# A change to a kernel

A Trainium2 kernel in raw Bass. Each change is traced through the code before it is run; then its result is given, and at the end why.

## The inputs

From the reference program:

~~~python
kernel_name = 'mk_xattn_seq_d4_seqx_r4_0c6d8c'
~~~

The reference program's inputs, by name, type and shape:

~~~text
x: float32 [2, 1024, 256]
ctx_1024: float32 [2, 77, 256]
mask_1xS2_bf0: bool [1, 77]
L0_xattn_norm1_scale: float32 [256]
L0_xattn_norm2_scale: float32 [256]
L0_xattn_Wq: float32 [256, 256]
L0_xattn_bq: float32 [256]
L0_xattn_Wk: float32 [256, 256]
L0_xattn_bk: float32 [256]
L0_xattn_Wv: float32 [256, 256]
L0_xattn_bv: float32 [256]
L0_xattn_Wz: float32 [256, 256]
L0_xattn_bz: float32 [256]
L0_xattn_Wgz: float32 [256, 256]
L0_xattn_bgz: float32 [256]
L0_xattn_Wgh: float32 [256, 256]
L0_xattn_bgh: float32 [256]
L0_xattn_Wg1: float32 [256, 64]
L0_xattn_bg1: float32 [64]
L0_xattn_Wg2: float32 [64, 256]
L0_xattn_bg2: float32 [256]
L0_xattn_Wgc1: float32 [256, 64]
L0_xattn_bgc1: float32 [64]
L0_xattn_Wgc2: float32 [64, 256]
L0_xattn_bgc2: float32 [256]
L0_xattn_Awq: float32 [256, 256]
L0_xattn_abq: float32 [256]
L0_xattn_Awk: float32 [256, 256]
L0_xattn_abk: float32 [256]
L0_xattn_Awv: float32 [256, 256]
L0_xattn_abv: float32 [256]
L0_xattn_Awo: float32 [256, 256]
L0_xattn_abo: float32 [256]
L0_xattn_Wf1: float32 [256, 1024]
L0_xattn_bf1: float32 [1024]
L0_xattn_Wf2: float32 [1024, 256]
L0_xattn_bf2: float32 [256]
L1_xattn_norm1_w: float32 [256]
L1_xattn_norm1_b: float32 [256]
L1_xattn_norm2_w: float32 [256]
L1_xattn_norm2_b: float32 [256]
L1_xattn_norm3_w: float32 [256]
L1_xattn_norm3_b: float32 [256]
L1_xattn_gamma1: float32 [256]
L1_xattn_gamma2: float32 [256]
L1_xattn_fc1_w: float32 [4, 256]
L1_xattn_fc1_b: float32 [4]
L1_xattn_fc2_w: float32 [256, 4]
L1_xattn_fc2_b: float32 [256]
L2_xattn_Wq: float32 [256, 256]
L2_xattn_bq: float32 [256]
L2_xattn_Wk: float32 [256, 256]
L2_xattn_bk: float32 [256]
L2_xattn_Wv: float32 [256, 256]
L2_xattn_bv: float32 [256]
L2_xattn_Wo: float32 [256, 256]
L2_xattn_ln_gamma: float32 [256]
L2_xattn_ln_beta: float32 [256]
L3_xattn_m_norm_w: float32 [256]
L3_xattn_in_proj_w: float32 [256, 1288]
L3_xattn_conv_w: float32 [768, 4]
L3_xattn_conv_b: float32 [768]
L3_xattn_dt_bias: float32 [8]
L3_xattn_A_log: float32 [8]
L3_xattn_D_skip: float32 [8]
L3_xattn_gnorm_w: float32 [512]
L3_xattn_out_proj_w: float32 [512, 256]
L3_xattn_ca_ln_w: float32 [256]
L3_xattn_ca_ln_b: float32 [256]
L3_xattn_Wq: float32 [256, 256]
L3_xattn_Wk: float32 [256, 256]
L3_xattn_Wv: float32 [256, 256]
L3_xattn_Wo: float32 [256, 256]
~~~

## The kernel

This version passes the check below. Parts that the changes do not touch are left out, as marked.

~~~python
# ... lines 1 to 3 stand in the diff
from concourse import mybir
F32 = mybir.dt.float32
BF16 = mybir.dt.bfloat16
I32 = mybir.dt.int32
U8 = mybir.dt.uint8
ALU = mybir.AluOpType
ACT = mybir.ActivationFunctionType
AX = mybir.AxisListType
P = 128
B, S, D, M = 2, 1024, 256, 77
DC = D // P
T = 512
J = S // T
SUB = T // P
# ... lines 18 to 27 left out
    vec, at = {}, 0
# ... lines 29 to 51 left out
CONST = {"ident": (0, 128), "mean": (128, 256), "last": (256, 384),
         "future": (396, 524), "ones": (524, 652), "steep": (390, 391), "eps6": (652, 653), "eps5": (653, 654), "neg": (660, 661), "sel": (661, 665), "half": (665, 667), "head": (667, 675), "row": (675, 678), "same": (678, 806), "copy": (806, 934), "pick": (934, 938), "unit": (938, 942), "later": (942, 943), "first": (943, 944)}
NCONST = 944
NPARTS = 6
def constants():
# ... lines 57 to 60 left out
    put("ident", np.eye(P))
# ... lines 62 to 75 left out
    put("half", (p[:, None] // 16 % 2 == np.arange(2)) * 16 ** -0.5)
# ... lines 77 to 84 left out
    put("first", r < 12)
# ... lines 86 to 93 left out
def xattn_stack_kernel(nc, xT, ctxT, mask, maskc, vecs, m0, m1, m2, rows6, consts, outT):
    vcol, nvec, mats, sizes = layout()
    with ExitStack() as ctx:
# ... lines 97 to 99 left out
        SHARED = (
            (("count", 1), ("q3b_mm", 1), ("sel_mm", J)),
# ... lines 102 to 109 left out
            (("g", 8 * (SWEEPS_BF + SWEEPS_F + 1)), ("dme0", 8)),
            (("z", 4 * J), ("dme1", 8)),
            (("zg", 4 * J), ("ldt", 1), ("dtx0", 8)),
            (("okc", 4), ("dtx1", 8)),
            (("dd", 4), ("dm0", 8)),
# ... lines 115 to 132 stand in the diff
            (("b1_pn", B * J), ("x41", J)),
            (("d_ln", 2 * B), ("ef0", 2 * J)),
            (("d_r", 2 * B), ("ef1", 2 * J)),
            (("b1_ex", B * J), ("xs0", J)),
            (("b1_pt", B * J), ("xs1", J)),
# ... lines 138 to 141 left out
        before, home = {}, {}
# ... lines 143 to 148 left out
        for names in STARTED.values():
# ... lines 150 to 154 left out
        def sem(name):
            name = home.get(name, name)
            if name not in sems:
                sems[name] = ctx.enter_context(nc.semaphore(name))
            return sems[name]
        def after(name, n):
            return sem(name), n + before.get(name, 0)
        X = sb("X", [P, DC, B, S])
# ... lines 163 to 173 left out
        IR = sb("IR", [P, B * J, SUB])
# ... lines 175 to 177 left out
        ps = ctx.enter_context(nc.psum_tensor("ps", [P, 8, 512], F32))
        def cn(name, rows=P):
            return CN[0:rows, CONST[name][0]:CONST[name][1]]
# ... lines 181 to 249 left out
        MXP = [VB[:, b * 1024:b * 1024 + T].rearrange("p (s n) -> p s n", s=SUB) for b in range(B)]
# ... lines 251 to 256 left out
        KEPT = sb("KEPT", [P, DC * B * M + 2 * D + 2 * P + B * 32])
        NXS = KEPT[:, 0:DC * B * M].rearrange("p (c n) -> p c n", c=DC)
        ECA, ECB = (KEPT[:, DC * B * M + k * D:DC * B * M + (k + 1) * D] for k in range(2))
# ... lines 260 to 277 left out
        UTK = c4r.take(SUB, P)
        USR = c4r.take(B, S)
        YSR = c4r.take(B, S)
        MN = c4r.take(B, SUB * J)
        assert c4r.at <= lower
        PE1 = [PX[n][:, 0:8 * T] for n in range(2)]
# ... lines 284 to 296 stand in the diff
        PT1 = [a[0:M, 0, :] for a in XC1]
        c7 = Carver(0)
        XBW = XBC * (T + TAPS - 1)
        xb = [c7.take(XBW) for _ in range(B)]
# ... lines 301 to 326 left out
        XT, WX, SE, YT = ([xb[b][:, k:k + 512] for b in range(B)] for k in (1024, 1536, 2048, 2560))
        LAM, ETR, DTR, LR = (ef[0][:, k * T:(k + 1) * T] for k in range(4))
        WR, RR = (ef[1][:, k * T:(k + 1) * T] for k in range(2))
        WM, EEN = (VB[:, k * T:(k + 1) * T].rearrange("p (s n) -> p s n", s=SUB) for k in range(2))
# ... lines 331 to 346 left out
        class Chain:
# ... lines 348 to 357 left out
            def turn(self):
# ... lines 359 to 363 left out
        def mm(out, lhsT, rhs, first=True, last=True):
            return nc.tensor.matmul(out, lhsT, rhs, start=first, stop=last)
# ... lines 366 to 373 left out
        def bc(a, n, axis):
            a = a.unsqueeze(axis)
            shape = list(a.shape)
            shape[axis] = n
            return a.broadcast_to(shape)
# ... lines 379 to 384 left out
        def rows(q):
            return slice(32 * q, 32 * q + 32)
# ... lines 387 to 425 left out
        def norm_dve(dve, p, j, src, rt, out, mean, xc=None, sq=None, units=BS, at=bank, between=None, then=None):
            if mean:
                for b in units:
                    nc.vector.tensor_tensor(sq[b][:, 0, :], src(b)[:, 0], src(b)[:, 1], ALU.add).then_inc(sem("norm_sum"), 1)
                for b in units:
                    dve.wait_ge(*after("norm_mean", CENTRED[p] + n2(j, b)))
                    nc.vector.tensor_tensor(xc[b], src(b), bc(at(b, 0), DC, 1), ALU.subtract).then_inc(sem("norm_xc"), 1)
# ... lines 433 to 437 left out
            for b in units:
                dve.wait_ge(*after("norm_rt", NORMS[p] + n2(j, b)))
                nc.vector.tensor_tensor(out(b), xc[b] if mean else src(b), bc(rt[b], DC, 1), ALU.mult).then_inc(sem("norm_xn"), 1)
# ... lines 441 to 453 left out
        def prep_act(act, p):
            act.wait_ge(*after("kv_vp", LAYER[p] + 1))
            if PARTS[p] == 1:
                nc.scalar.activation(VS[:, 0, :, :].rearrange("m b n -> m (b n)"), ps[0:M, V_BANK[p], :], ACT.Copy).then_inc(sem("kv_vs"), 1)
                return
            act.wait_ge(*after("vz", 1))
            for k in range(2):
                half = slice(16 * k, 16 * k + 16)
# ... lines 462 to 464 left out
        def prep_dve(dve, p, bias):
            for g in range(2):
                keys = ps[:, K_BANK[p] + g, 0:B * M]
                dve.wait_ge(*after("kv_kp", 2 * LAYER[p] + g + 1))
                if p == "a3":
                    nc.vector.scalar_tensor_tensor(out=KF[:, 0, g, :, :], in0=keys.rearrange("p (b m) -> p b m", b=B), scalar=32 ** -0.5,
                                                   in1=bc(KEEP[:, :], B, 1), op0=ALU.mult, op1=ALU.mult).then_inc(sem("kv_kb"), 1)
                for k in range(PARTS[p]) if p != "a3" else ():
                    nc.vector.tensor_scalar(KF[:, k, g, :, :].rearrange("p b m -> p (b m)"), keys, v(bias, g),
                                            32 ** -0.5 if PARTS[p] == 1 else cn("half")[:, k:k + 1], ALU.add, ALU.mult).then_inc(sem("kv_kb"), 1)
# ... lines 475 to 511 left out
                    last = nc.tensor.transpose(bank(b, 0)[:, s * P:(s + 1) * P], MXP[b][:, s, :], cn("ident"))
# ... lines 513 to 563 left out
        def maxima_dve(dve, p, j, second=None):
            for i, (g, k) in enumerate(key_sets(p)):
                for b in BS:
# ... lines 567 to 570 left out
                    nc.vector.tensor_reduce(where[:, :, :, i] if PARTS[p] == 1 else where[:, :, 2 * k:2 * k + 2, 2 * g:2 * g + 2],
                                            ps[:, 4 * b:4 * b + 4, 0:HALF].rearrange("p r (s m) -> p r s m", m=M), AX.X, ALU.max, negate=True).then_inc(sem("att_mx"), 1)
# ... lines 573 to 597 left out
        def mamba_order():
            for j in range(J):
# ... lines 600 to 623 left out
                for s in range(SUB):
# ... lines 625 to 634 left out
        def xs(b, j):
            return X[:, :, b, tj(j)]
        @block.sync
        def _(sp):
# ... lines 639 to 654 left out
            with sp.Fori(0, J) as j:
                for b in BS:
                    sp.wait_ge(*after("y", n2(j, b)))
                    sp.dma_start(outT[:, :, b, tj(j)], X[:, :, b, tj(j)]).then_inc(sem("st"), 16)
            sp.wait_ge(*after("st", 16 * B * J))
        @block.gpsimd
        def _(pool):
            nc.gpsimd.dma_start(X[:, :, :, :].rearrange("p c b s -> p (c b s)"), xT).then_inc(sem("ld_x"), 16)
# ... lines 663 to 671 left out
            def shares(q):
                pool.wait_ge(*after("b1_ri", q + 1))
                pr = PR[q % B][q // B][:, 0:4, 0:M]
                nc.gpsimd.tensor_tensor(pr, pr, bc(RS[:, q % B, q // B, 0:4], M, 2), ALU.mult).then_inc(sem("b1_pn"), 1)
# ... lines 676 to 678 left out
            nc.gpsimd.memset(MX4.rearrange("p t n -> p (t n)"), 0.0).then_inc(sem("mz"), 1)
# ... lines 680 to 682 left out
            for k in range(2):
                nc.gpsimd.memset(ONE2[:, k, 16 * k:16 * k + 16], 1.0).then_inc(sem("oz"), 1)
            for q in UNITS[B:]:
                shares(q)
            for mo in range(DC):
# ... lines 688 to 694 stand in the diff
                nc.gpsimd.memset(STATE[b], 0.0).then_inc(sem("m0"), 1)
            h3 = lambda a: a.rearrange("p (h n) -> p h n", h=HM)
            for piece, b, j, s in mamba_order():
                if piece == "s1":
                    q = B * j + b
                    pool.wait_ge(*after(of("dtx", b), 4 * j + s + 1))
                    nc.gpsimd.tensor_tensor(h3(WX[b]), h3(XT[b]), bc(WM[:, s, 32 * q:32 * q + HM], PD, 2), ALU.mult).then_inc(sem(of("wx", b)), 1)
            for b in BS:
                pool.wait_ge(*after(of("y7", b), SUB * J))
            nc.gpsimd.memset(VB[:, 0:B * 1024], 0.0).then_inc(sem("mz"), 1)
        @block.tensor
        def _(pe):
            pe.wait_ge(*after("ld_cn", 16))
            def spare(to, n):
                mm(ps[:, to, 0:n], cn("ident"), CN[:, 0:n])
            for n in range(3):
                spare(0, T)
# ... lines 712 to 722 left out
            for c in range(DC):
                last = nc.tensor.transpose(ps[:, 6, c * P:(c + 1) * P], F6C[:, c * P:(c + 1) * P], cn("ident"))
            last.then_inc(sem("s_mm"), 1)
            pe.wait_ge(*after("e6", 1))
            for c in range(DC):
                last = nc.tensor.transpose(ps[:, 7, c * P:(c + 1) * P], E6[:, c * P:(c + 1) * P], cn("ident"))
# ... lines 729 to 733 left out
            for n in range(2):
                spare(3, T)
            wk_, wz = w("WkT", 2), w("WzT", 2)
            for j in range(J):
                for b in BS:
# ... lines 739 to 753 left out
                    for t, to in ((FT6, 6), (ET6, 7)):
                        for c in range(DC):
                            last = mm(ps[:, to, 0:P], t[:, c, :], t[:, c, :], c == 0, c == DC - 1)
# ... lines 757 to 783 left out
                for b in BS:
                    pe.wait_ge(*after("gg", n2(j, b)))
                    for k, (lo, mo, to) in enumerate(((0, 0, 3), (0, 1, 1), (64, 0, 0), (64, 1, 2))):
                        if k == 2:
                            pe.wait_ge(*after("zg", nk(j, 4, 2 * b + 1)))
                        mm(bank(b, to), WA[lo:lo + 64, mats["Wg2c"][1] + mo * P:mats["Wg2c"][1] + (mo + 1) * P], GG[b][lo:lo + 64, :]).then_inc(sem("gam_mm"), 1)
# ... lines 790 to 832 left out
            def counted():
                pe.wait_ge(*after("okc", 2 * B))
                mm(ps[0:1, 1, T - 8:T - 4], cn("ones")[:, 0:1], OKC[:, :]).then_inc(sem("count"), 1)
# ... lines 836 to 892 left out
            def scores1(q, at):
                b, span = part_of(q)
# ... lines 895 to 905 left out
                    last = nc.tensor.transpose(at[0:M, s * P:(s + 1) * P], PR[q % B][q // B][:, s, 0:M], cn("ident"))
                last.then_inc(sem("b1_tr"), 1)
            def mlp(j):
                items = MLP[j]
                for i in range(len(items) + 1):
                    for b in BS:
                        at = bank(b, i % 2)
                        if i >= 2 and i < len(items):
                            read = items[i - 2]
# ... lines 915 to 922 left out
                            else:
                                pe.wait_ge(*after("ff", nk(j, 16, 2 * read + b)))
# ... lines 925 to 964 left out
            for n in range(2):
                spare(0, T)
# ... lines 967 to 972 left out
            spare(3, T)
            spare(3, 256)
# ... lines 975 to 980 left out
            spare(3, 256)
# ... lines 982 to 984 left out
            spare(1, T)
            spare(1, T)
            spare(1, 192)
            for q in UNITS[B:]:
                turned1(q, bank1(q, 1))
            for q in UNITS:
                pe.wait_ge(*after("b1_pt", q + 1))
                last = mm(ps[rows(q), 0, :], NF[0:M, q % B, :], PT1[q])
# ... lines 993 to 1001 left out
            spare(2, 256)
            pe.wait_ge(*after("u5", 1))
            mm(ps[:, 3, :], G6, U5).then_inc(sem("wu_mm"), 1)
            spare(2, 448)
            pe.wait_ge(*after("wu", 1))
            mm(ps[:, 4, :], cn("same"), WU).then_inc(sem("var_mm"), 1)
            def linear(mo, to):
                for q in UNITS:
                    last = mm(ps[:, to + q, :], ECA[rows(q), mo * P:(mo + 1) * P], U5[rows(q)])
                last.then_inc(sem("e_mm"), 1)
            spare(2, 384)
            pe.wait_ge(*after("v_ln", 1))
            linear(0, 4)
            spare(2, 256)
            pe.wait_ge(*after("q3c", 1))
            pe.wait_ge(*after("u6", 1))
            for s in range(SUB):
                last = nc.tensor.transpose(ps[:, 1, s * P:(s + 1) * P], U6[:, s * P:(s + 1) * P], cn("ident"))
            last.then_inc(sem("ut_mm"), 1)
            spare(2, 448)
            pe.wait_ge(*after("ut", 1))
            for q in UNITS:
                mm(ps[:, q, :], cn("copy")[rows(q)], U6[rows(q)]).then_inc(sem("rep_mm"), 1)
            pe.wait_ge(*after("xev", 1))
# ... lines 1026 to 1062 stand in the diff
                    k = 4 * i + g
                    last = mm(ps[rows(g), KEEPS[n], :], UTK[:, g, 32 * (B * i + b):32 * (B * i + b) + 32], PE1[n % 2][:, k * T:(k + 1) * T], i == 0, i == 1)
                last.then_inc(sem("o6_mm"), 1)
            def den(n):
                pe.wait_ge(*after("o6c", n + 1))
                mm(ps[:, KEEPS[n], :], cn("row")[:, 1:2].broadcast_to([P, P]), O6[n]).then_inc(sem("den_mm"), 1)
            def output(n):
                pe.wait_ge(*after("oo", n + 1))
# ... lines 1071 to 1132 stand in the diff
            queries2(0, [0])
            den(3)
            pe.wait_ge(*after("x2", 6))
            queries2(0, [1])
            output(3)
            pe.wait_ge(*after("x2", 4 * B))
# ... lines 1139 to 1145 left out
            def first_squares(g):
                for b in BS:
# ... lines 1148 to 1150 left out
                    else:
                        pe.wait_ge(*after("ra_sqs", b + 1))
                        mm(bank(0, 2 + b), cn("mean"), SQA[b][:, 0, :]).then_inc(sem("ra_ms"), 1)
# ... lines 1154 to 1173 left out
            for piece, b, j, s in mamba_order():
# ... lines 1175 to 1177 left out
                if piece == "in":
# ... lines 1179 to 1181 left out
                    elif k == 0 and b == 0:
                        pe.wait_ge(*after("ra_xn", 1))
                    elif k == 0:
                        pe.wait_ge(*after("ra_xn", 2))
# ... lines 1186 to 1228 left out
                elif piece == "rows":
# ... lines 1230 to 1232 left out
                    pe.wait_ge(sem("rows"), 1)
                    pe.wait_ge(*after(of("iev", 1), 6))
                    for k in range(SUB):
                        last = nc.tensor.transpose(ps[:, 6, k * P:(k + 1) * P], LR[:, k * P:(k + 1) * P], cn("ident"))
# ... lines 1237 to 1239 left out
                        last = nc.tensor.transpose(ps[:, 5, k * P:(k + 1) * P], WR[:, k * P:(k + 1) * P], cn("ident"))
                    last.then_inc(sem("rows_mm"), 1)
                    pe.wait_ge(sem("ltm"), 1)
                    mm(ps[:, 7, :], cn("last"), RN[0]).then_inc(sem("een_mm"), 1)
                elif piece == "sel":
                    pe.wait_ge(sem("lparts"), 1)
                    pe.wait_ge(sem("ld_sel"), 16)
                    if j:
                        pe.wait_ge(*after(of("y7", 0), SUB * j))
# ... lines 1249 to 1295 left out
                        last = nc.tensor.transpose(bank(b, 0)[:, c * P:(c + 1) * P], CV[b][:, c, sub], cn("ident"))
                    last.then_inc(sem(of("xt_mm", b)), 1)
                    nc.tensor.transpose(bank(b, 1)[:, 0:P], CV[b][:, 4, sub], cn("ident"))
# ... lines 1299 to 1324 left out
                elif piece == "out":
                    pe.wait_ge(*after(of("y7", b), SUB * j + SUB))
# ... lines 1327 to 1373 left out
        def _(act):
            act.wait_ge(*after("ld_cn", 16))
            act.wait_ge(*after("ld_vec", 16))
            def squares1(q):
                b, span = part_of(q)
                nc.scalar.activation(SQR1[q], X[:, :, b, span], ACT.Square).then_inc(sem("norm_sq"), 1)
# ... lines 1380 to 1394 left out
            for t, k in ((FT6, 6), (ET6, 7)):
                act.wait_ge(*after("s_mm", k - 5))
                nc.scalar.activation(t, ps[:, k, 0:DC * P].rearrange("p (c n) -> p c n", c=DC), ACT.Copy).then_inc(sem("ft6"), 1)
# ... lines 1398 to 1400 left out
            nc.scalar.activation(GS, ps[:, 7, 0:P], ACT.Copy, scale=D ** -0.5).then_inc(sem("g6"), 1)
# ... lines 1402 to 1405 left out
            for j in range(J):
# ... lines 1407 to 1414 left out
                for b in BS:
                    act.wait_ge(*after("z", nk(j, 4, 2 * b + 1)))
                    nc.scalar.activation(Z16[:, :, b, tj(j)], Z[:, :, b, tj(j)], ACT.Copy).then_inc(sem("z16"), 1)
# ... lines 1418 to 1427 left out
                for b in BS:
                    for k, (dst, bias, to) in enumerate(((GB[b][:, 0], v("bg2", 0), 3), (GB[b][:, 1], v("bg2", 1), 1),
                                                         (SQ[b][:, 0], v("bgc2", 0), 0), (SQ[b][:, 1], v("bgc2", 1), 2))):
                        act.wait_ge(*after("gam_mm", nk(j, 8, 4 * b + k)))
                        nc.scalar.activation(dst, bank(b, to), ACT.Sigmoid, bias=bias).then_inc(sem("gam"), 1)
# ... lines 1433 to 1439 left out
            def gates(j, to=UG, between=None):
                for q in range(2 * B):
# ... lines 1442 to 1444 left out
                    for mo in range(DC):
                        act.wait_ge(*after("hm", nk(j, 8, 2 * q + mo)))
                        act.wait_ge(*after("h", nk(j, 8, 4 + 2 * q + mo)))
                        nc.scalar.activation(to[b][mo], bank(b, 2 * jj + mo), ACT.Sigmoid).then_inc(sem("g"), 1)
# ... lines 1449 to 1475 left out
            for n, (b, mo) in enumerate(AHEAD):
                act.wait_ge(*after("vx_mm", n + 1))
                act.wait_ge(*after("h", 8 * (SWEEPS_BF + SWEEPS_F + 1) + 6 + 2 * b))
                nc.scalar.activation(VX[b][:, mo, :], bank(b, mo), ACT.Copy).then_inc(sem("vx"), 1)
# ... lines 1480 to 1502 left out
            def weighted(q):
                b, span = part_of(q)
                act.wait_ge(*after("norm_xn", NORMS["l1"] + q + 1))
                for c in range(DC):
                    nc.scalar.activation(X[:, c, b, span], XC1[q][:, c, :], ACT.Identity, bias=v("l1b2", c), scale=v("l1w2", c)).then_inc(sem("f"), 1)
# ... lines 1508 to 1511 left out
            def turned1(q, at):
                act.wait_ge(*after("b1_tr", q + 1))
                nc.scalar.activation(PT1[q], at[0:M, :], ACT.Copy).then_inc(sem("b1_pt"), 1)
            def mlp(j):
                for i, item in enumerate(MLP[j]):
                    if item in ("square", "scores"):
                        nc.scalar.preload_act_table_set("natural_log_exp_and_others")
                    for b in BS:
# ... lines 1520 to 1526 left out
                        elif item == "turned":
# ... lines 1528 to 1546 left out
            for q in UNITS[B:]:
                b, span = part_of(q)
                act.wait_ge(*after("norm_xn", NORMS["l1"] + q + 1))
                nc.scalar.activation(X[:, 0, b, span], XC1[q][:, 0, :], ACT.Identity, bias=v("l1b2", 0), scale=v("l1w2", 0)).then_inc(sem("f"), 1)
# ... lines 1551 to 1555 left out
            act.wait_ge(*after("h4_mm", 1))
            nc.scalar.activation(U5, ps[:, 0, :], ACT.Gelu, bias=v("fc1b")).then_inc(sem("h4"), 1)
            nc.scalar.preload_act_table_set("natural_log_exp_and_others")
            nc.scalar.activation(cb("A"), v("alog"), ACT.Exp).then_inc(sem("expa"), 1)
            act.wait_ge(*after("var_mm", 1))
            nc.scalar.activation(VR, ps[:, 4, :], ACT.Ln, bias=cn("eps5")).then_inc(sem("v_ln"), 1)
            act.wait_ge(*after("v_ln", 1))
            nc.scalar.activation(VR, VR, ACT.Exp, scale=-0.5).then_inc(sem("v_r"), 1)
            def linear(mo):
                act.wait_ge(*after("e_mm", mo + 1))
                nc.scalar.activation(XE[mo], ps[:, 4:8, :].rearrange("p q n -> p (q n)"), ACT.Copy).then_inc(sem("xev"), 1)
            linear(0)
            act.wait_ge(*after("ut_mm", 1))
            nc.scalar.activation(UTK.rearrange("p s n -> p (s n)"), ps[:, 1, :], ACT.Copy).then_inc(sem("ut"), 1)
            for q in UNITS[:B]:
                b, span = part_of(q)
                act.wait_ge(*after("rep_mm", q + 1))
                nc.scalar.activation(USR[:, b, span], ps[:, q, :], ACT.Copy).then_inc(sem("us"), 1)
            for q in UNITS[B:]:
                b, span = part_of(q)
                act.wait_ge(*after("rep_mm", B * J + q + 1))
# ... lines 1577 to 1584 stand in the diff
                nc.scalar.activation(RD[n], ps[:, KEEPS[n], :], ACT.Ln).then_inc(sem("d_ln"), 1)
                act.wait_ge(*after("d_ln", n + 1))
                nc.scalar.activation(RD[n], RD[n], ACT.Exp, scale=-1.0).then_inc(sem("d_r"), 1)
            for n in range(2 * B):
                if n == 1:
# ... lines 1590 to 1598 stand in the diff
                for b in BS:
                    for mo in range(DC):
                        act.wait_ge(*after("q2_mm", nk(j, 4, 2 * b + mo)))
                        if j == 0 and b and mo:
                            act.wait_ge(*after("x2_mm", 4 * B))
                        nc.scalar.activation(QS[b][:, mo, :], bank(b, 2 * j + mo), ACT.Identity, bias=v("bq2", mo)).then_inc(sem("att_q"), 1)
            def first_roots(g, b):
                for u in BS:
# ... lines 1607 to 1612 left out
                    elif b == 0:
                        act.wait_ge(*after("ra_ms", u + 1))
# ... lines 1615 to 1625 left out
            for piece, b, j, s in mamba_order():
                n = 4 * j + s
                if piece == "in":
# ... lines 1629 to 1640 left out
                    nc.scalar.activation(XB[b][:, k, TAPS - 1:], inbank(b, j, k), ACT.Copy)
# ... lines 1642 to 1652 left out
                elif piece == "sq":
                    act.wait_ge(*after("x3", 4 * J))
                    for u in BS:
                        nc.scalar.activation(SQ7[u], X[:, :, u, T:2 * T], ACT.Square).then_inc(sem("norm_sq"), 1)
# ... lines 1657 to 1667 left out
                elif piece == "rows":
                    prep_act(act, "a3")
                    act.wait_ge(sem("rows_mm"), 1)
                    nc.scalar.activation(RN[0], ps[:, 6, :], ACT.Copy).then_inc(sem("ltm"), 1)
# ... lines 1672 to 1675 left out
                elif piece == "sel":
# ... lines 1677 to 1679 left out
                    nc.scalar.activation(AE[j], ps[:, 3, :], ACT.Identity, bias=cn("first"), scale=cn("later")).then_inc(sem("ab"), 1)
# ... lines 1681 to 1700 left out
                elif piece == "s1":
# ... lines 1702 to 1711 left out
                    nc.scalar.activation(XT[b], bank(b, 0), ACT.Copy).then_inc(sem(of("dtx", b)), 1)
                    act.wait_ge(*after(of("g7_mm", b), n + 1))
                    nc.scalar.activation(BT[b], bank(b, 1)[:, 0:P], ACT.Copy).then_inc(sem(of("bt", b)), 1)
# ... lines 1715 to 1719 left out
                elif piece == "out":
                    act.wait_ge(*after(of("y7", b), SUB * j + SUB))
# ... lines 1722 to 1748 left out
        def _(dve):
# ... lines 1750 to 1757 left out
            TT(CXC, CX[:, :, :], bc(ps[:, 4, 0:B * M], DC, 1), ALU.subtract).then_inc(sem("cn_xc"), 1)
# ... lines 1759 to 1761 left out
            def normed1(q):
                b, span = part_of(q)
                dve.wait_ge(*after("norm_rt", NORMS["r1"] + q + 1))
                TT(XN[:, :, b, span], X[:, :, b, span], bc(RTR1[q], DC, 1), ALU.mult).then_inc(sem("norm_xn"), 1)
# ... lines 1766 to 1845 left out
            def sweep(j, dst, gate=lambda q: UGB[q % B], opg=OPG, z=Z, aa=AAB, gz=GZB, between=None, last=False):
                for q in range(2 * B + 1):
                    if q == 2 and between:
                        between()
                    if q >= 1:
                        jj, b = (q - 1) // B, (q - 1) % B
                        span = slice(1, T + 1)
# ... lines 1853 to 1855 left out
                        half = slice(jj * T, (jj + 1) * T)
# ... lines 1857 to 1859 left out
                        for mo in range(DC):
                            first = dst[:, mo, b, 0, T * jj:T * jj + 1]
                            nc.vector.tensor_tensor_scan(dst[:, mo, b, jj, span], aa[b][:, mo, :], gz[b][:, mo, :],
                                                         first, ALU.mult, ALU.add).then_inc(sem("h"), 1)
# ... lines 1864 to 1877 left out
            def counted():
                dve.wait_ge(*after("count", 1))
# ... lines 1880 to 1905 left out
            def added0(j):
                for b in BS:
                    for mo in range(DC):
                        xd = X[:, mo, b, tj(j)]
# ... lines 1910 to 1916 left out
            def normed0(j):
                if j == 0:
                    dve.wait_ge(*after("wf1", 2))
                for b in BS:
                    dve.wait_ge(*after("norm_rt", NORMS["r2"] + n2(j, b)))
                    TT(XCM[j][b], xs(b, j), bc(RTB[b], DC, 1), ALU.mult).then_inc(sem("norm_xn"), 1)
            def mlp_added(j):
                for b in BS:
                    dve.wait_ge(*after("f2_mm", n2(j, b)))
                    for mo in range(DC):
                        xd = X[:, mo, b, tj(j)]
                        ins = STT(out=xd, in0=bank(b, 2 + mo), scalar=v("bf2", mo), in1=xd, op0=ALU.add, op1=ALU.add)
                    ins.then_inc(sem("x1"), 1)
            def weighted1(q):
                b, span = part_of(q)
                dve.wait_ge(*after("norm_xn", NORMS["l1"] + q + 1))
                TS(X[:, 1, b, span], XC1[q][:, 1, :], v("l1w2", 1), v("l1b2", 1), ALU.mult, ALU.add).then_inc(sem("fd"), 1)
            def context1(units, at, between=None, then=None):
                dve.wait_ge(*after("x1", units[-1] + 1))
                norm_dve(dve, "l1", 0, lambda q: X[:, :, part_of(q)[0], part_of(q)[1]], RT1, lambda q: XC1[q], True, XC1, SQ1, units, at("mean"), between, then)
                for q in units:
# ... lines 1938 to 1940 left out
                    ch.link(nc.vector.tensor_reduce(MX[:, b, k, 0:4], sc, AX.X, ALU.max, negate=True))
                    TT(PR[b][k][:, 0:4, 0:M], sc, bc(MX[:, b, k, 0:4], M, 2), ALU.add).then_inc(sem("b1_sh"), 1)
                for q in units:
                    dve.wait_ge(*after("b1_ex", q + 1))
                    b, k = q % B, q // B
                    ch.link(nc.vector.tensor_reduce(RS[:, b, k, 0:4], PR[b][k][:, 0:4, 0:M], AX.X, ALU.add))
                    nc.vector.reciprocal(RS[:, b, k, 0:4], RS[:, b, k, 0:4]).then_inc(sem("b1_ri"), 1)
            def ahead_added(*at):
                if at in ((), (0, 1)):
                    for n, (b, mo) in enumerate(AHEAD):
                        dve.wait_ge(*after("vx", n + 1))
                        xd = X[:, mo, b, tj(0)]
                        ins = TT(xd, xd, VX[b][:, mo, :], ALU.add)
# ... lines 1954 to 1965 left out
            TS(NEG3[:, :].rearrange("p (h m) -> p h m", h=4), bc(KEEP[:, :], 4, 1), cn("neg"), None, ALU.mult)
# ... lines 1967 to 1990 left out
            for q in UNITS[B:]:
                b, span = part_of(q)
                dve.wait_ge(*after("rep_mm", q + 1))
                nc.vector.tensor_copy(USR[:, b, span], ps[:, q, :]).then_inc(sem("us"), 1)
            for q in UNITS[:B]:
                b, span = part_of(q)
                dve.wait_ge(*after("rep_mm", B * J + q + 1))
                TS(YSR[:, b, span], ps[:, 4 + q, :], cn("row")[:, 2:3], None, ALU.add).then_inc(sem("ys"), 1)
            for c in range(4):
                TS(w("Wout", 4)[:, c, :], w("Wout", 4)[:, c, :], v("gnw", c), None, ALU.mult)
            def maxima(i, at):
                dve.wait_ge(*after("p1", i + 1))
                nc.vector.tensor_reduce(MN[:, 0, 2 * i:2 * i + 2], ps[:, at:at + 4, :].rearrange("p (t k) n -> p t (k n)", t=2), AX.X, ALU.max,
# ... lines 2004 to 2021 stand in the diff
            def scaled(n):
                dve.wait_ge(*after("d_r", n + 1))
                dve.wait_ge(*after("o6c", n + 1))
                TT(O6[n], O6[n], RD[n], ALU.mult).then_inc(sem("oo"), 1)
            def added(n):
                b, half = n // 2, n % 2
# ... lines 2028 to 2047 stand in the diff
            kept(2)
            added(1)
            scaled(2)
            added(2)
            kept(3)
            scaled(3)
            added(3)
            dve.wait_ge(*after("x2", 4 * B))
            dve.wait_ge(*after("mz", 3))
            def added2(j):
                for b in BS:
                    for mo in range(DC):
                        xd = X[:, mo, b, tj(j)]
                        dve.wait_ge(*after("o2_mm", nk(j, 4, 2 * b + mo)))
                        STT(out=xd, in0=bank(b, mo), scalar=cb("xb2", mo), in1=xd, op0=ALU.add, op1=ALU.add).then_inc(sem("o2"), 1)
                dve.wait_ge(*after("o2", nk(j, 4, 3)))
            def weighted2(j):
                for b in BS:
                    dve.wait_ge(*after("norm_xn", NORMS["x3"] + n2(j, b)))
                    for c in range(DC):
                        TS(X[:, c, b, tj(j)], XC[b][:, c, :], v("lg2", c), v("lb2", c), ALU.mult, ALU.add).then_inc(sem("x3"), 1)
# ... lines 2069 to 2072 left out
            def first_normed():
                for b in BS:
                    dve.wait_ge(*after("norm_rt", NORMS["x3"] + b + 1))
                    TT(XC[b], XC[b], bc(RT2[b], DC, 1), ALU.mult).then_inc(sem("norm_xn"), 1)
                weighted2(0)
                dve.wait_ge(*after("x3", 4))
                for b in BS:
                    ins = TT(SQA[b], X[:, :, b, 0:T], X[:, :, b, 0:T], ALU.mult)
# ... lines 2081 to 2089 left out
            for b in BS:
                TT(SQ2[b][:, 0, :], X[:, 0, b, tj(0)], X[:, 1, b, tj(0)], ALU.add).then_inc(sem("norm_sum"), 1)
            for b in BS:
                dve.wait_ge(*after("norm_mean", CENTRED["x3"] + b + 1))
                TT(XC[b], xs(b, 0), bc(bank(b, 0), DC, 1), ALU.subtract).then_inc(sem("norm_xc"), 1)
            attn_dve(dve, "a2", 1, first_sums, None, first_normed)
            for b in BS:
                dve.wait_ge(*after("ra_rt", b + 1))
                TT(XN3[b], X[:, :, b, 0:T], bc(RTA[b], DC, 1), ALU.mult).then_inc(sem("ra_xn"), 1)
# ... lines 2099 to 2101 left out
            TS(IDB, cn("ident"), 1.0, None, ALU.mult)
# ... lines 2103 to 2106 left out
            def conv(b, j, first):
                dve.wait_ge(*after(of("iev", b), 10 * j + first + 2))
                if first == 4 and j == 0:
# ... lines 2110 to 2118 left out
            def sums3(j):
                for u in BS:
                    TT(SQL[u][:, 0, :], X[:, 0, u, tj(j)], X[:, 1, u, tj(j)], ALU.add).then_inc(sem("norm_sum"), 1)
            def centred3(j):
                for u in BS:
                    dve.wait_ge(*after("norm_mean", CENTRED["l3"] + n2(j, u)))
                    TT(XL[u], xs(u, j), bc(bank(0, 2 + u), DC, 1), ALU.subtract).then_inc(sem("norm_xc"), 1)
# ... lines 2126 to 2132 left out
            def scaled3(j):
                for u in BS:
                    dve.wait_ge(*after("norm_rt", NORMS["l3"] + n2(j, u)))
                    TT(XL[u], XL[u], bc(RTL[u], DC, 1), ALU.mult).then_inc(sem("norm_xn"), 1)
# ... lines 2137 to 2146 left out
            for piece, b, j, s in mamba_order():
# ... lines 2148 to 2168 left out
                elif piece == "xq":
                    for u in BS:
                        dve.wait_ge(*after("norm_rt", NORMS["r3"] + u + 1))
                        TT(XN3[B + u], X[:, :, u, T:2 * T], bc(RT7[u], DC, 1), ALU.mult).then_inc(sem("norm_xn"), 1)
                elif piece == "dt":
# ... lines 2174 to 2184 left out
                    ins.then_inc(sem("rows"), 1)
                    dve.wait_ge(sem("rows"), 1)
# ... lines 2187 to 2190 left out
                    TT(WR.rearrange("p (s n) -> p s n", s=SUB), nls, lr[:, :, P - 1:P].broadcast_to([P, SUB, P]), ALU.add).then_inc(sem("led"), 1)
# ... lines 2192 to 2199 left out
                elif piece == "s2":
                    dve.wait_ge(*after(of("dme", b), n + 1))
                    TT(DM[b], DM[b], bc(bank(b, 1)[:, P:2 * P], HM, 1), ALU.mult).then_inc(sem(of("dm", b)), 1)
# ... lines 2203 to 2220 left out
                elif piece == "out":
# ... lines 2222 to 2228 left out
                    for mo in range(DC):
                        xd, t = X[:, mo, b, j * T:(j + 1) * T], (YT[b], SE[b])[mo]
# ... lines 2231 to 2234 left out
            def output3(j):
                for b in BS:
                    for mo in range(DC):
                        xd = X[:, mo, b, tj(j)]
# ... lines 2239 to 2325 left out
~~~

## The check

Each version is built for the chip and then run in the instruction-level simulator with its race detector on. The run must end, and the outputs must be finite and agree with the reference within bounds. A version can fail by a data race, a semaphore race, a deadlock, NaN or inf, wrong values, a read of memory that it has not written, or a refusal by the build. The simulator fills memory that was never written with NaN and refuses most reads of bytes that still belong to an earlier tile. The race detector takes semaphore waits and drains, with what follows from them, as order. Queue order serves between TensorE's matmuls and transposes, except in the row-tile case below; on another engine it does not order a compute instruction's write after an earlier compute instruction's read, whatever the distance. It also counts as data races, when nothing orders them, two engines on one PSUM bank and 32-partition quadrant, reads included; two matmuls from different row tiles of one tiling mode into one bank and quadrant; and two Pool instructions in which different Q7 cores both read or both write the same 16 partitions, the cores being counted from each operand's start partition. A wait on an engine's compute instruction covers its earlier compute instructions. Most reads of SBUF or PSUM bytes last written under another tensor's name are refused, padding included.

## Change 1, to the kernel above

~~~diff
--- before.py
+++ after.py
@@ -1,3 +1,4 @@
+import itertools
 from contextlib import ExitStack
 import numpy as np
 import concourse.bass as bass
@@ -115,18 +116,18 @@
             (("xr", B * J), ("dtr", 1), ("dm1", 8)),
             (("wf1", 2), ("wx0", 8)),
             (("ad", 4), ("iev0", 10 * J)),
-            (("p1", 12), ("g7_mm0", 8)),
+            (("p1", 14), ("g7_mm0", 8)),
             (("rep_mm", 8), ("ra_sqs", B), ("g7_mm1", 8)),
-            (("mn", 12), ("ra_ms", B), ("s70", 8)),
+            (("mn", 14), ("ra_ms", B), ("s70", 8)),
             (("us", 4), ("ra_ln", B), ("s71", 8)),
             (("ys", 4), ("ra_rt", B), ("yr0", 8)),
-            (("p2", 18), ("ra_xn", B), ("yr1", 8)),
-            (("mx4", B), ("y70", 8)),
-            (("mr_mm", B), ("y71", 8)),
+            (("p2", 20), ("ra_xn", B), ("yr1", 8)),
+            (("mx4", 2 * B), ("y70", 8)),
+            (("mr_mm", 2 * B), ("y71", 8)),
             (("o6c", 2 * B), ("cv0", 6 * J)),
             (("oo", 2 * B), ("cv1", 6 * J)),
-            (("um", B), ("wx1", 8)),
-            (("p2e", 18), ("iev1", 10 * J)),
+            (("um", 2 * B), ("wx1", 8)),
+            (("p2e", 20), ("iev1", 10 * J)),
             (("e_mm", 2), ("o6_mm", 4 * B), ("dm_mm0", 8)),
             (("den_mm", 2 * B), ("dm_mm1", 8)),
             (("b1_ri", B * J), ("x40", J)),
@@ -284,13 +285,9 @@
         XE = [PX[1][:, mo * 4 * T:(mo + 1) * 4 * T] for mo in range(DC)]
         O6 = [QS[n // 2][:, n % 2, :] for n in range(2 * B)]
         RD = [XC[n // 2][:, n % 2, :] for n in range(2 * B)]
-        TILES = {0: ((0, 2, 0), (2, 3, 2), (3, 5, 0), (5, 6, 2), (6, 8, 0)),
-                 1: ((0, 2, 0), (2, 3, 2), (3, 5, 0), (5, 6, 2), (6, 8, 0)),
-                 2: ((0, 2, 0), (2, 4, 4), (4, 6, 0), (6, 8, 4)),
-                 3: ((0, 2, 0), (2, 4, 4), (4, 6, 0), (6, 8, 4))}
-        DONE = (0, 5, 10, 14, 18)
+        TILES = ((0, 2, 0), (2, 3, 2), (3, 5, 0), (5, 6, 2), (6, 8, 0))
         KEEPS = (3, 3, 3, 7)
-        OUTS = (2, 6)
+        OUTS = ((4, 6), (4, 6), (4, 6), (2, 6))
         MX4 = VB[:, 0:J * SUB * P].rearrange("p (t n) -> p t n", n=P)
         XC1, SQ1 = XC + QS, ST + [PT[b][:, 0:2] for b in range(B)]
         RT1 = RTB + [PT[b][:, 2] for b in range(B)]
@@ -688,7 +685,7 @@
                 pool.wait_ge(*after("xev", mo + 1))
                 xd = X[:, mo, :, :].rearrange("p b (h t) -> p h b t", h=J)
                 nc.gpsimd.tensor_tensor(xd, xd, XE[mo].rearrange("p (h b t) -> p h b t", h=J, b=B), ALU.add).then_inc(sem("xe"), 1)
-            pool.wait_ge(*after("um", B))
+            pool.wait_ge(*after("um", 2 * B))
             nc.gpsimd.memset(VB[:, 0:B * 1024], 0.0).then_inc(sem("mz"), 1)
             pool.wait_ge(*after("x3", 4 * J))
             for b in BS:
@@ -1026,37 +1023,46 @@
             for q in UNITS:
                 mm(ps[:, 4 + q, :], GS[rows(q)], U6[rows(q)]).then_inc(sem("rep_mm"), 1)
             pe.wait_ge(*after("us", B * J))
-            spare(0, T)
-            spare(0, 256)
-            def maxima(i, to, times=1):
-                for g in tuple(range(4)) * times:
+            linear(1, 0)
+            spare(4, 256)
+            turn = itertools.count()
+            def strip():
+                return rows(next(turn) % 4)
+            def maxima(i, to):
+                for g in range(4):
                     t, half = 2 * i + g // 2, g % 2
-                    last = mm(ps[:, to + g, :], USR[rows(g), 0, t * P:(t + 1) * P], YSR[rows(g), 0, half * T:(half + 1) * T])
+                    r = strip()
+                    last = mm(ps[:, to + g, :], USR[r, 0, t * P:(t + 1) * P], YSR[r, 0, half * T:(half + 1) * T])
                 last.then_inc(sem("p1"), 1)
-            def maxima1(t):
-                if t >= 2:
-                    pe.wait_ge(*after("mn", t + 3))
-                for half in range(2):
-                    g = 2 * (t % 2) + half
-                    last = mm(ps[:, 4 + g, :], USR[rows(g), 1, t * P:(t + 1) * P], YSR[rows(g), 1, half * T:(half + 1) * T])
+            def maxima1(t, times=1):
+                b, k = t // 8, t % 8
+                if t >= 6:
+                    pe.wait_ge(*after("mn", t - 3))
+                for n in range(2 * times):
+                    half, r = n % 2, strip()
+                    last = mm(ps[:, 4 + 2 * (t % 2) + half, :], USR[r, b, k * P:(k + 1) * P], YSR[r, b, half * T:(half + 1) * T])
                 last.then_inc(sem("p1"), 1)
-            def turned(b, to):
-                pe.wait_ge(*after("mx4", b + 1))
-                for t in range(SUB * J):
-                    last = nc.tensor.transpose(ps[:, to + t // 4, (t % 4) * P:(t % 4 + 1) * P], MX4[:, t, :], cn("ident"))
+            def turned(n):
+                pe.wait_ge(*after("mx4", n + 1))
+                if n:
+                    pe.wait_ge(*after("p2e", 5 * n - 1))
+                for t in range(SUB):
+                    last = nc.tensor.transpose(ps[:, 2 if n else 0, t * P:(t + 1) * P], MX4[:, 4 * (n % 2) + t, :], cn("ident"))
                 last.then_inc(sem("mr_mm"), 1)
-            def weights(n, m, read):
+            def weights(n, m):
                 b, half = n // 2, n % 2
-                first, past, to = TILES[n][m]
-                if read:
-                    pe.wait_ge(*after("p2e", read))
+                first, past, to = TILES[m]
+                if m < 2:
+                    pe.wait_ge(*after("um", n + 1))
+                if m != 1 and n + m:
+                    pe.wait_ge(*after("p2e", 5 * n + max(0, m - 1)))
                 for k in range(first, past):
-                    g = k % 4
-                    last = mm(ps[:, to + k - first, :], YSR[rows(g), b, k * P:(k + 1) * P], USR[rows(g), b, half * T:(half + 1) * T])
+                    r = strip()
+                    last = mm(ps[:, to + k - first, :], YSR[r, b, k * P:(k + 1) * P], USR[r, b, half * T:(half + 1) * T])
                 last.then_inc(sem("p2"), 1)
             def values(n, i):
                 b = n // 2
-                pe.wait_ge(*after("p2e", DONE[n + 1] if i else DONE[n] + (3 if n < 2 else 2)))
+                pe.wait_ge(*after("p2e", 5 * n + (5 if i else 3)))
                 if i == 0 and n in (1, 2):
                     pe.wait_ge(*after("d_ln", n))
                 for g in range(4):
@@ -1071,62 +1077,62 @@
                 for mo in range(DC):
                     if n:
                         pe.wait_ge(*after("x2", 2 * (n - 1) + mo + 1))
-                    mm(ps[:, OUTS[mo], :], ECB[:, mo * P:(mo + 1) * P], O6[n]).then_inc(sem("x2_mm"), 1)
+                    mm(ps[:, OUTS[n][mo], :], ECB[:, mo * P:(mo + 1) * P], O6[n]).then_inc(sem("x2_mm"), 1)
             def queries2(j, batches):
                 lin_pe(pe, "q2_mm", j, w("Wq2", 2), lambda b, c: X[:, c, b, tj(j)], (2 * j, 2 * j + 1), None, batches)
             pe.wait_ge(*after("ys", B * J))
             maxima(0, 4)
-            maxima(1, 0, 2)
+            pe.wait_ge(*after("xev", 2))
+            maxima(1, 0)
             pe.wait_ge(*after("mn", 1))
-            maxima(2, 4, 2)
-            pe.wait_ge(*after("mn", 2))
-            maxima(3, 0, 2)
-            pe.wait_ge(*after("mn", 3))
-            linear(1, 4)
-            pe.wait_ge(*after("mn", 4))
-            turned(0, 0)
-            pe.wait_ge(*after("xev", 2))
-            maxima1(0)
-            maxima1(1)
-            pe.wait_ge(*after("um", 1))
-            weights(0, 0, 0)
-            weights(0, 1, 0)
-            maxima1(2)
-            weights(0, 2, 1)
-            maxima1(3)
-            weights(0, 3, 2)
-            maxima1(4)
+            maxima1(4, 2)
+            maxima1(5, 2)
+            turned(0)
+            maxima1(6)
+            weights(0, 0)
+            weights(0, 1)
+            maxima1(7)
+            weights(0, 2)
+            maxima1(8)
+            weights(0, 3)
+            maxima1(9)
             values(0, 0)
-            weights(0, 4, 3)
-            maxima1(5)
-            weights(1, 0, 5)
-            weights(1, 1, 4)
-            maxima1(6)
+            weights(0, 4)
+            turned(1)
             values(0, 1)
-            weights(1, 2, 6)
-            maxima1(7)
+            maxima1(10)
+            weights(1, 0)
+            weights(1, 1)
+            maxima1(11)
+            weights(1, 2)
             den(0)
-            weights(1, 3, 7)
-            turned(1, 4)
+            maxima1(12)
+            weights(1, 3)
             values(1, 0)
-            weights(1, 4, 8)
+            maxima1(13)
+            weights(1, 4)
+            turned(2)
             values(1, 1)
-            pe.wait_ge(*after("um", 2))
-            weights(2, 0, 10)
-            weights(2, 1, 0)
+            maxima1(14)
+            weights(2, 0)
+            weights(2, 1)
+            maxima1(15)
+            weights(2, 2)
             den(1)
-            weights(2, 2, 11)
+            weights(2, 3)
+            values(2, 0)
+            weights(2, 4)
+            turned(3)
+            values(2, 1)
             output(0)
-            weights(2, 3, 12)
-            values(2, 0)
-            weights(3, 0, 13)
-            values(2, 1)
-            weights(3, 1, 14)
+            weights(3, 0)
+            weights(3, 1)
             output(1)
+            weights(3, 2)
             den(2)
-            weights(3, 2, 15)
-            weights(3, 3, 16)
+            weights(3, 3)
             values(3, 0)
+            weights(3, 4)
             output(2)
             values(3, 1)
             pe.wait_ge(*after("x2", 2))
@@ -1577,8 +1583,8 @@
                 nc.scalar.activation(YSR[:, b, span], ps[:, 4 + q, :], ACT.Identity, bias=cn("row")[:, 2:3]).then_inc(sem("ys"), 1)
             linear(1)
             def weights(n, m):
-                first, past, to = TILES[n][m]
-                act.wait_ge(*after("p2", DONE[n] + m + 1))
+                first, past, to = TILES[m]
+                act.wait_ge(*after("p2", 5 * n + m + 1))
                 nc.scalar.activation(PE1[n % 2][:, first * T:past * T], ps[:, to:to + past - first, :].rearrange("p k n -> p (k n)"), ACT.Exp).then_inc(sem("p2e"), 1)
             def den(n):
                 act.wait_ge(*after("den_mm", n + 1))
@@ -1590,9 +1596,9 @@
                     act.wait_ge(*after("xe", 2))
                 elif n:
                     act.wait_ge(*after("o6_mm", 2 * n - 2))
-                for m in range(len(TILES[n])):
+                for m in range(len(TILES)):
                     weights(n, m)
-                    if n and m == (2 if n == 1 else 1):
+                    if n and m == 2:
                         den(n - 1)
             den(3)
             def queries2(j):
@@ -2004,18 +2010,22 @@
                                         negate=True).then_inc(sem("mn"), 1)
             def maxima1(t):
                 at = 4 + 2 * (t % 2)
-                dve.wait_ge(*after("p1", t + 5))
-                nc.vector.tensor_reduce(MN[:, 1, t:t + 1], ps[:, at:at + 2, :].rearrange("p k n -> p (k n)"), AX.X, ALU.max, negate=True).then_inc(sem("mn"), 1)
-            def turned(b):
-                dve.wait_ge(*after("mn", 8 * b + 4))
-                if b == 0:
+                dve.wait_ge(*after("p1", t - 1))
+                nc.vector.tensor_reduce(MN[:, t // 8, t % 8:t % 8 + 1], ps[:, at:at + 2, :].rearrange("p k n -> p (k n)"), AX.X, ALU.max, negate=True).then_inc(sem("mn"), 1)
+            def turned(n):
+                b, half = n // 2, n % 2
+                dve.wait_ge(*after("mn", 4 * n + 2))
+                if n == 0:
                     dve.wait_ge(*after("mz", 2))
-                else:
-                    dve.wait_ge(*after("mr_mm", 1))
-                nc.vector.tensor_copy(MX4.rearrange("p t (g n) -> p t g n", g=4)[:, :, :, 6], bc(MN[:, b, :], 4, 2)).then_inc(sem("mx4"), 1)
-            def lowered(b, at):
-                dve.wait_ge(*after("mr_mm", b + 1))
-                TT(USR[:, b, :], USR[:, b, :], ps[:, at:at + 2, :].rearrange("p k n -> p (k n)"), ALU.add).then_inc(sem("um"), 1)
+                elif n > 1:
+                    dve.wait_ge(*after("mr_mm", n - 1))
+                nc.vector.tensor_copy(MX4[:, 4 * half:4 * half + 4].rearrange("p t (g n) -> p t g n", g=4)[:, :, :, 6],
+                                      bc(MN[:, b, 4 * half:4 * half + 4], 4, 2)).then_inc(sem("mx4"), 1)
+            def lowered(n):
+                b, half = n // 2, n % 2
+                dve.wait_ge(*after("mr_mm", n + 1))
+                span = USR[:, b, half * T:(half + 1) * T]
+                TT(span, span, ps[:, 2 if n else 0, :], ALU.add).then_inc(sem("um"), 1)
             def kept(n):
                 dve.wait_ge(*after("o6_mm", 2 * n + 2))
                 nc.vector.tensor_copy(O6[n], ps[:, KEEPS[n], :]).then_inc(sem("o6c"), 1)
@@ -2028,20 +2038,31 @@
                 for mo in range(DC):
                     xd = X[:, mo, b, half * T:(half + 1) * T]
                     dve.wait_ge(*after("x2_mm", 2 * n + mo + 1))
-                    TT(xd, ps[:, OUTS[mo], :], xd, ALU.add).then_inc(sem("x2"), 1)
-            for i in range(4):
-                maxima(i, 4 * (i % 2 == 0))
+                    TT(xd, ps[:, OUTS[n][mo], :], xd, ALU.add).then_inc(sem("x2"), 1)
+            maxima(0, 4)
+            maxima(1, 0)
             turned(0)
-            lowered(0, 0)
-            for t in range(6):
-                maxima1(t)
-            kept(0)
-            for t in range(6, 8):
+            maxima1(4)
+            lowered(0)
+            for t in range(5, 8):
                 maxima1(t)
             turned(1)
-            lowered(1, 4)
+            maxima1(8)
+            lowered(1)
+            maxima1(9)
+            kept(0)
+            maxima1(10)
+            maxima1(11)
+            turned(2)
+            maxima1(12)
+            lowered(2)
+            maxima1(13)
+            kept(1)
+            maxima1(14)
+            maxima1(15)
+            turned(3)
             scaled(0)
-            kept(1)
+            lowered(3)
             dve.wait_ge(*after("xe", 2))
             scaled(1)
             added(0)
~~~

### Trace

1. Hunks in diff order.
 - Import `itertools`.
 - `SHARED` counts: `p1` and `mn` 12→14, `p2` and `p2e` 18→20, `mx4`, `mr_mm` and `um` 2→4.
 - `TILES` becomes one five-piece tuple, `DONE` goes, and `OUTS` is given per n.
 - Pool waits for `um` 4 before it clears VB.
 - PE, after `us`: `spare(0, T)` and `spare(0, 256)` are replaced by `linear(1, 0)` (banks 0-3) and `spare(4, 256)` (bank 4). `strip()` rotates row strips. `maxima1`, `turned`, `weights` and `values` get new waits, and `turned` and `weights` new banks.
 - PE sequence: `linear(1, 4)` is removed after `mn` 3, `wait xev 2` moves before `maxima(1, 0)`, and work is interleaved per half.
 - ACT: `weights` indices and the place of `den` change. No hunk touches ACT's `linear`.
 - DVE: `maxima1`, `turned` and `lowered` go per half, and the order changes.

2. Counts. `p1`: `maxima(0)` and `maxima(1)` give 1 and 2, then t=4..15 give t-1, ending at 14. `mn` is the same. `p2` and `p2e`: 4×5=20. `mx4`, `mr_mm` and `um`: 4 each. These match `SHARED`.

3. Does the PE/DVE loop over banks 4-7 hold? `maxima1(4)` (banks 4,5) and `maxima1(5)` (6,7) follow `mn` 1, which ends the read of 4-7. `maxima1(6)` waits `mn` 3, which is t=4's read of banks 4,5. A middle trip, t=10, waits `mn` 7 = t 8. The last, t=15, waits `mn` 12 = t 13. The bank parity matches, so this closes on `pe.wait_ge(*after("mn", t - 3))`.

4. Does a cycle of waits form?
 - DVE `turned(0)` needs `mn` 2, and `lowered(0)` needs `mr_mm` 1. PE issues `turned(0)` after t=4,5 and needs only `mx4` 1.
 - PE t=7 needs `mn` 4 (t=5), which DVE reads after `lowered(0)`.
 - DVE `turned(1)` needs `mn` 6 (t=7). PE's `turned(1)` follows t=9, whose wait `mn` 6 is met by DVE t=7.
 - `kept(0)` needs `o6_mm` 2, issued before PE's t=10.
 - Middle: PE t=12 needs `mn` 9 (t=10), which DVE reaches after `kept(0)`. `values(1, 0)` needs `p2e` 8 and `d_ln` 1, and ACT runs `den(0)` at n=1, m=2, after PE's `den(0)`.
 - `kept(1)` needs `o6_mm` 4, issued before PE t=14. `turned(3)` needs `mn` 14, which DVE reaches before it.
 No cycle appears in the printed waits.

5. Are USR bytes altered while the raw values are still needed? `lowered(0)` writes USR[:, 0, 0:512]. Tiles t=4..7 use columns 512..1023 of b=0. Half 1 is lowered after DVE has read t=7, since `turned(1)` waits `mn` 6. For b=1, `lowered(2)` touches t=8..11, all read by then (`mn` 10). This closes.

6. `turned(n)` in bank 2 for n>0: the wait `p2e` 5n-1 covers m=3 of set n-1, which held bank 2. `weights(n, 1)` then waits `um` n+1, so DVE has read bank 2. For n=0, bank 0 was last read by `maxima(1, 0)`. DVE's `turned(0)` waits for `mn` 2, and PE's waits for `mx4` 1, so the order carries over.

7. Who reads the result of `linear(1, 0)`? PE: `last = mm(ps[:, to + q, :], ECA[...], U5[...])` with to=0 writes banks 0, 1, 2, 3 and raises `e_mm` to 2. ACT's printed helper is `act.wait_ge(*after("e_mm", mo + 1))`, then `nc.scalar.activation(XE[mo], ps[:, 4:8, :]...)`. It has no bank argument, and `linear(1)` remains a context line in the ACT hunk. The hunk offsets also agree: the PE hunk leaves +6 and the ACT hunk starts at 1577→1583, so nothing between them was edited. ACT therefore reads banks 4-7 for XE[1], not 0-3.

8. What is in banks 4-7 at that time, and is the read ordered? PE runs `pe.wait_ge(*after("ys", B * J))`, then `maxima(0, 4)`, writing banks 4, 5, 6 and 7. `ys` 4 is met by ACT's and DVE's YSR copies, and ACT issues `linear(1)` after them. The PE's `xev` 2 wait stands only after `maxima(0, 4)`. So no wait orders ACT's read of banks 4-7 against PE's `maxima(0, 4)` writes. The Trainium skill's PSUM page says that two engines on one bank and quadrant at once are a collision error, reads included. DVE's `maxima(0, 4)` reads the same banks after `p1` 1, again with nothing ordering it against ACT. Whatever the timing, XE[1] also receives leftovers from the GS product or maxima scores instead of ECA·U5.

9. Is `spare(4, 256)` ordered against the readers of bank 4? Bank 4 holds `mm(ps[:, 4 + q, :], GS[rows(q)], U6[rows(q)])` for q=0, and DVE reads it with `TS(YSR[:, b, span], ps[:, 4 + q, :], ...)` raising `ys`. Before `spare(4, 256)`, PE has waited only for `us` 4, while the `ys` wait comes after it. DVE issues its `us` copies before its YSR read of bank 4, so `us` 4 says nothing of that read. PE writes bank 4, columns 0..255, while DVE may still be reading it. This is a second unordered pair, and it is met earlier in the program. The removed `spare(0, ...)` went to bank 0, whose USR reader `us` covers.

10. Is the write of banks 0-3 by `linear(1, 0)` itself safe? The USR copies from `ps[:, q, :]` are all behind `us` 4, and PE waits for that. `maxima(1, 0)` waits for `xev` 2, but that increment comes from a read of the wrong banks. Banks 0-3 are only overwritten there by PE itself. This part is clean as to order.

11. `OUTS`: n=0..2 use banks 4 and 6, after the last `maxima1(15)`. `output(0)` follows `turned(3)`, whose `mx4` 4 follows DVE's `mn` 14 wait, so banks 4-7 are free. n=3 uses 2 and 6. Bank 2 was last used by `weights(3, 3)`, and `values(3, 1)` waits `p2e` 20. This closes. The rotating row strips write different banks within each call, so two row tiles meet in one bank only across a wait on its reader.

12. Weighing: `spare(4, 256)` against DVE's YSR read of bank 4 comes first, and ACT's `ps[:, 4:8, :]` read against `maxima(0, 4)` comes next. Both lack any ordering wait, so a race detector that goes by order should report them on every schedule. The wrong XE[1] would also give wrong values, but only at the outputs. The forecast is a data race on PSUM banks 4-7.

Verdict before the run: it fails with a data race (chance of passing: 3 in 100).

### Result

The version failed with a data race.

~~~text
PsumBankConflict: PSUM bank conflict (core 0): PE WRITE(ps) and the earlier DVE READ(ps) both use PSUM bank 4, partitions 0-31, and nothing orders them: the earlier instruction is DVE instruction #290 and engine PE is only synchronized with DVE instructions through #289.
Prior Instruction I-5018 : DVE TensorScalarPtr wait:S[rep_mm_ra_sqs_g7_mm1]>=5 out=[dt.float32@AR_set+4608:[[26640, 128], [1, 512]]] in=[dt.float32@ps_set+2048:[[4096, 128], [1, 512]], dt.float32@CN_set+677:[[944, 128], [1, 1]]] op0=AluOpType.add reverse0=False op1=AluOpType.bypass reverse1=False apply_transpose=False is_tensor_scalar_addr=False is_scalar_tensor_tensor=False is_tensor_tensor_scan=False negate_second_output=False  update:S[ys_ra_rt_yr0]++1
Current Instruction I-1296 :  PE Matmult out=[dt.float32@ps_set+2048:[[4096, 128], [1, 256]]] in=[dt.float32@CN_set:[[944, 128], [1, 256]], dt.float32@CN_set:[[944, 128], [1, 128]]] start_tensor_calc=True stop_tensor_calc=True tile_size=(128, 128) tile_position=(0, 0) 
~~~

## Trying a fix

Step 9 found it: I-1296 is `spare(4, 256)`, I-5018 DVE's `YSR` copy (#290); PE's sync stops at #289. Banks 0-3 are free after `us`. Step 7's `ps[:, 4:8, :]` read is mended too, and, against step 11, `maxima1` with `times` 2, which puts two strips in one bank.

~~~diff
--- before.py
+++ after.py
@@ -1024,6 +1024,6 @@
                 mm(ps[:, 4 + q, :], GS[rows(q)], U6[rows(q)]).then_inc(sem("rep_mm"), 1)
             pe.wait_ge(*after("us", B * J))
+            spare(0, 256)
             linear(1, 0)
-            spare(4, 256)
             turn = itertools.count()
             def strip():
@@ -1039,6 +1039,7 @@
                 if t >= 6:
                     pe.wait_ge(*after("mn", t - 3))
-                for n in range(2 * times):
-                    half, r = n % 2, strip()
+                strips = [strip() for half in range(2)]
+                for half in tuple(range(2)) * times:
+                    r = strips[half]
                     last = mm(ps[:, 4 + 2 * (t % 2) + half, :], USR[r, b, k * P:(k + 1) * P], YSR[r, b, half * T:(half + 1) * T])
                 last.then_inc(sem("p1"), 1)
@@ -1570,5 +1571,5 @@
             def linear(mo):
                 act.wait_ge(*after("e_mm", mo + 1))
-                nc.scalar.activation(XE[mo], ps[:, 4:8, :].rearrange("p q n -> p (q n)"), ACT.Copy).then_inc(sem("xev"), 1)
+                nc.scalar.activation(XE[mo], ps[:, 4 - 4 * mo:8 - 4 * mo, :].rearrange("p q n -> p (q n)"), ACT.Copy).then_inc(sem("xev"), 1)
             linear(0)
             act.wait_ge(*after("ut_mm", 1))
~~~

`us` 4 clears bank 0 for the spare product, and `linear(1, 0)` overwrites it in PE order. ACT then reads banks 0-3 behind `e_mm` 2, and `xev` 2 holds `maxima(1, 0)` back. Repeated `maxima1` products keep one strip per bank; four draws instead of eight leave the rotation as it was. No semaphore total moves. The rest of the waits recount clean, so the remaining risk lies in left-out lines and shared semaphores. Chance of passing: 85 in 100.

The patched version passed the check.

The run confirms that the patched version meets the check; a chip run is not shown. The patch cures all three printed faults and adds no wait. The spare product keeps its 256 columns but no longer stands between `linear(1, 0)` and the `ys` wait; directly after that wait, bank 4 would also be free. The `XE` and strip hunks were never run alone, so their separate need rests on the code.

## Why change 1 failed

The rule for the reported pair is the check's: two engines on one PSUM bank and 32-partition quadrant need an order, reads included. Before the change the spare products went to bank 0, whose `USR` reader `us` covers, and bank 4 was next written after the `ys` wait.

The faults behind it have their own rules. ACT's copy into `XE[1]` must name the banks that `linear` wrote. Two matmuls from different row tiles of one tiling mode may not meet in one bank and quadrant unordered, and queue order does not serve there. The old `maxima` repeated with `rows(g)`, so a repeat used its bank's own strip again.

A chip can be harmed too: by the Trainium skill's PSUM page an overlap of two engines raises `PSUM_COLLISION` and mostly gives the reader wrong data, and an earlier PE write would replace columns 0 to 255 of the bank 4 product that `YSR` needs.

The trace in hindsight. The forecast of a data race was right. Step 9 decided it, naming the exact pair.

Step 11 is false: "two row tiles meet in one bank only across a wait on its reader". The strip count is 8 after `maxima(0, 4)` and `maxima(1, 0)`, so in the failing version `maxima1(4, 2)` draws strips 0, 1, 2, 3: bank 4 gets strips 0 and 2, bank 5 gets 1 and 3, with no wait. `maxima1(5, 2)` does the same in banks 6 and 7. The patched version draws one strip per half and repeats it.

The fault of steps 7 and 8, ACT's `linear(1)` reading banks 4 to 7, is real by the code, but no run reported it. In the patched version `4 - 4 * mo` gives banks 0 to 3 for `XE[1]`.

To carry over. When a filler matmul or a product moves to another PSUM bank, list that bank's last reads and writes on each other engine and check that the waits before the write cover them, not only an earlier instruction of that engine, and that the consumer's bank moved too. When a repeat count meets a rotating row strip, run the repeats by hand for two strips in one bank and quadrant with no wait between them.
